# A change to a kernel

A Trainium2 kernel in raw Bass. Each change is traced through the code before it is run; then its result is given, and at the end why.

## The inputs

From the reference program:

~~~python
kernel_name = 'mk_cond_resid_d2_seqx_r8_0d1b16'
~~~

The reference program's inputs, by name, type and shape:

~~~text
x: float32 [8, 128, 512]
itok_Bx16_0_63: int32 [8, 16]
itok_B_207_1644: int32 [8]
itok_B_0_7: int32 [8]
L0_cond_Wq: float32 [4096, 512]
L0_cond_Wk: float32 [1024, 512]
L0_cond_Wv: float32 [1024, 512]
L0_cond_Wo: float32 [512, 4096]
L0_cond_q_norm_w: float32 [128]
L0_cond_k_norm_w: float32 [128]
L0_cond_k_cache: float32 [64, 32, 8, 128]
L0_cond_v_cache: float32 [64, 32, 8, 128]
L1_cond_W: float32 [512, 512]
L1_cond_Wr: float32 [8, 512]
L1_cond_A: float32 [8, 16, 512]
L1_cond_B: float32 [8, 512, 16]
~~~

## The kernel

This version passes the check below. Parts that the changes do not touch are left out, as marked.

~~~python
from contextlib import ExitStack
import numpy as np
import concourse.bass as bass
from concourse import mybir
F32 = mybir.dt.float32
F32R = mybir.dt.float32r
BF16 = mybir.dt.bfloat16
I32 = mybir.dt.int32
U32 = mybir.dt.uint32
ALU = mybir.AluOpType
ACT = mybir.ActivationFunctionType
AX_X = mybir.AxisListType.X
P = 128
B = 8
S = 128
HID = 512
D = 128
HALF = D // 2
HK = 8
REP = 4
HQ = HK * REP
PAGES, PSIZE, NPP = 64, 32, 16
L = PSIZE * NPP
KEYS = L + S
# ... lines 25 to 27 left out
KC = HID // P
QW = REP * D
WW = QW + 2 * D
NH = REP + 1
G = HK * B
# ... lines 33 to 38 stand in the diff
LANG_BIAS = 5.0
LORA_SCALING = 32.0 / 16.0
THETA = 10000.0
C_INVF = 0
C_IDENT = C_INVF + HALF
C_EXPERT = C_IDENT + P
C_ROW = C_EXPERT + E
C_SLOT = C_ROW + 1
C_END = C_SLOT + 1
I_BLOCK = 0
I_LEN = I_BLOCK + B * CT
I_LANG = I_LEN + B
I_END = I_LANG + B
TWO_PI = 2.0 * np.pi
TWO_PI_A = 6.28125
TWO_PI_B = float(np.float32(int((TWO_PI - TWO_PI_A) * 2**20) / 2**20))
TWO_PI_C = float(np.float32(TWO_PI - TWO_PI_A - TWO_PI_B))
PI_BELOW = 3.1415925
UNITS = ["O", "T0", "Q", "T1", "Y", "T2", "QT", "KTC", "KV", "KTN", "T3", "TN"]
NU = len(UNITS)
NBANK = 4
TURN_X = {(6, "Q"): 0, (6, "KV"): 1, (7, "Q"): 2, (7, "QT"): 3, (7, "KTC"): 4, (7, "KTN"): 5, (7, "KV"): 6}
def attention_lora(nc, xT, x, wqkv, wo, kv, normw, kpos, consts, ints, w1, wB, out):
    with ExitStack() as ctx:
        def sb(name, shape, dt=F32):
            return ctx.enter_context(nc.sbuf_tensor(name, shape, dt))
        def sem(name):
            return ctx.enter_context(nc.semaphore(name))
        xt_hi, xt_lo = sb("xt_hi", [P, KC, B * S], F32R), sb("xt_lo", [P, KC, B * S], F32R)
        w_raw = sb("w_raw", [P, KC * WW])
        w_hi, w_lo = sb("w_hi", [P, KC * WW], F32R), sb("w_lo", [P, KC * WW], F32R)
        wo_raw = sb("wo_raw", [P, REP * HID])
        wo_hi, wo_lo = sb("wo_hi", [P, REP * HID], F32R), sb("wo_lo", [P, REP * HID], F32R)
        kv_raw = sb("kv_raw", [P, 2, CT, 2 * D])
        y = sb("y", [P, B, HID])
        mask = sb("mask", [P, B, KEYS], BF16)
        cos = sb("cos", [P, B, HALF])
        sin = sb("sin", [P, B, D])
        cst = sb("cst", [P, C_END])
        cin = sb("cin", [P, I_END], I32)
        nw = sb("nw", [P, NH, D])
        raw = sb("raw", [P, 2, WW])
        wr = sb("wr", [P, NH, D])
        u = sb("u", [P, NH, D])
        rot = sb("rot", [P, NH, D])
        m2 = sb("m2", [P, NH, D])
        qt_hi, qt_lo = sb("qt_hi", [P, QW], F32R), sb("qt_lo", [P, QW], F32R)
        kt_hi, kt_lo = sb("kt_hi", [P, KEYS], F32R), sb("kt_lo", [P, KEYS], F32R)
# ... lines 87 to 93 stand in the diff
        recip = sb("recip", [P, 2, REP])
# ... lines 95 to 97 left out
        mhalf = sb("mhalf", [P, NH])
        pos = sb("pos", [P, B])
# ... lines 100 to 105 stand in the diff
        logits = sb("logits", [P, B, E])
        top = sb("top", [P, B, 8])
        topi = sb("topi", [P, B, 8], U32)
        topf = sb("topf", [P, B, 2])
        gd = sb("gd", [P, B])
        ge = sb("ge", [P, B])
        gs = sb("gs", [P, B])
        gw = sb("gw", [P, 2, B])
        gate = sb("gate", [P, 2, B, E])
        ident = cst[:, C_IDENT:C_IDENT + P]
        wh = w_hi[:].rearrange("p (k n) -> p k n", k=KC)
        wl = w_lo[:].rearrange("p (k n) -> p k n", k=KC)
        wrw = w_raw[:].rearrange("p (k n) -> p k n", k=KC)
# ... lines 119 to 140 stand in the diff
        def has(i, off):
            return not isinstance(i, int) or 0 <= i + off < G
        def wait(eng, s, i, off, per=1, nth=None):
            add = off * per + (per if nth is None else nth)
            if isinstance(i, int):
                if i + off >= 0:
                    eng.wait_ge(s, i * per + add)
            else:
                eng.wait_ge(s, (i if per == 1 else i * per) + add)
# ... lines 150 to 154 left out
        def bank(unit):
            return ps_w[:, UNITS.index(unit) % NBANK, :]
# ... lines 157 to 162 stand in the diff
            n = UNITS.index(unit)
            while True:
                n -= NBANK
                if n < 0:
                    n, b = n + NU, b - 1
                if b < -2:
                    return
                s, per, nth, off = FREES[UNITS[n]]
                if turned(i, b, UNITS[n]) is not None:
                    pe.wait_ge(d_xlo, B + turned(i, b, UNITS[n]) + 1)
                    return
                if has(i, b + off):
                    wait(pe, s, i, b + off, per, nth)
                    return
# ... lines 177 to 183 stand in the diff
            for k, (a_hi, a_lo, b_hi, b_lo) in enumerate(pairs):
                if before is not None:
                    before(k)
                nc.tensor.matmul(out_ap, a_hi, b_hi, start=start and k == 0, stop=False)
# ... lines 188 to 213 stand in the diff
                sp.wait_ge(d_wolo, h * 4)
                sp.dma_start(wo_raw[:], wo[h]).then_inc(s_woraw, 16)
            with sp.Fori(1, HK) as h:
                next_weights(h)
            sp.wait_ge(d_wlo, HK * SPLITS)
            sp.dma_start(w_raw[:, 0:KC * WL], w1[:, :]).then_inc(s_wraw, 16)
            sp.wait_ge(d_wolo, HK * 4)
# ... lines 221 to 229 stand in the diff
            def gather(b):
                pool.wait_ge(d_rows, 1)
                nc.gpsimd.tensor_scalar(rows[:, b % B, :], rows[:, b % B, :], float(PAGES * PSIZE), None,
                                        ALU.add).then_inc(p_rows, 1)
# ... lines 234 to 283 left out
                gather_dma(0, b)
# ... lines 285 to 291 stand in the diff
            with pool.Fori(B, G - B, B) as i:
# ... lines 293 to 297 left out
        def _(act):
            def split_w(k0, k1, c0, c1):
                nc.scalar.activation(wh[:, k0:k1, c0:c1], wrw[:, k0:k1, c0:c1], ACT.Copy).then_inc(a_whi, 1)
            def split_wo(h):
# ... lines 302 to 310 stand in the diff
                    act.wait_ge(pe_xt, c + 1)
                    nc.scalar.activation(xt_hi[:, :, c * S:(c + 1) * S], bank(unit).rearrange("p (k s) -> p k s", k=KC),
                                         ACT.Copy).then_inc(a_xhi, 1)
            def step(i, b):
# ... lines 315 to 323 left out
                def probs(h):
                    wait(act, pe_t, i, b, 4, h + 1)
                    nc.scalar.activation(pt_hi[:, 0:CT, h, :], bank(f"T{h}").rearrange("p (t q) -> p t q", t=CT),
                                         ACT.Copy).then_inc(a_pt, 1)
                def query_weights(k):
                    if has(i, B):
                        if k == 0:
# ... lines 331 to 336 stand in the diff
                        act.wait_ge(s_woraw, i * 2 + 16)
# ... lines 338 to 351 left out
                if has(i, b):
                    exps(0)
                    norm(0)
                    exps(1)
# ... lines 356 to 365 stand in the diff
                    norm(2)
                if b == 1:
                    output_weights(2)
# ... lines 369 to 374 stand in the diff
                    output_weights(3)
                if b == B - 3:
                    query_weights(0)
                if b == B - 2 and has(i, B):
# ... lines 379 to 389 stand in the diff
                    norm(3)
                if b == 0:
# ... lines 392 to 402 stand in the diff
                    wait(act, pe_qt, i, g1)
                    nc.scalar.activation(qt_hi[:], bank("QT"), ACT.Copy).then_inc(a_qt, 1)
# ... lines 405 to 410 left out
                if has(i, b):
# ... lines 412 to 418 stand in the diff
                act.wait_ge(s_w0[k], 16)
                split_w(k, k + 1, 0, QW)
            split_w(0, KC // 2, QW, WW)
            split_w(KC // 2, KC, QW, WW)
            act.wait_ge(d_ang, 1)
            ang = ps[:, 0, 0:B * HALF].rearrange("p (b d) -> p b d", b=B)
# ... lines 425 to 430 stand in the diff
                for b in range(B):
# ... lines 432 to 456 stand in the diff
                return nc.vector.tensor_tensor(out_ap, full, hi.bitcast(F32), ALU.subtract)
            def split_w(k0, k1, c0, c1):
                low(wl[:, k0:k1, c0:c1], wrw[:, k0:k1, c0:c1], wh[:, k0:k1, c0:c1]).then_inc(d_wlo, 1)
            def split_wo(i, h):
                dve.wait_ge(a_wohi, (i >> 1) + (h + 1))
# ... lines 462 to 471 stand in the diff
                    dve.wait_ge(a_xhi, B + c + 1)
                    low(xt_lo[:, :, c * S:(c + 1) * S], bank(unit).rearrange("p (k s) -> p k s", k=KC),
                        xt_hi[:, :, c * S:(c + 1) * S]).then_inc(d_xlo, 1)
            def step(i, b):
# ... lines 476 to 494 left out
                def query_weights(k):
                    if has(i, B):
                        dve.wait_ge(a_whi, next_split(i, k))
                        split_w(k, k + 1, 0, QW)
                def key_value_weights(c):
# ... lines 500 to 505 stand in the diff
                    over_sum(0)
                if has(i, g1):
# ... lines 508 to 513 stand in the diff
                    query_weights(2)
                if has(i, b):
# ... lines 516 to 524 stand in the diff
                    wait(dve, p_wr, i, g1)
                    wait(dve, d_ss, i, g1)
# ... lines 527 to 530 left out
                if has(i, g1):
                    wait(dve, d_u, i, g1)
# ... lines 533 to 538 stand in the diff
                    split_wo(i, 2)
# ... lines 540 to 543 left out
                if b == B - 3:
                    query_weights(0)
                if b == B - 2:
# ... lines 547 to 558 stand in the diff
                    nc.vector.tensor_tensor(yb, bank("Y"), yb, ALU.add).then_inc(d_y, 1)
                if b == 0:
# ... lines 561 to 571 stand in the diff
                    wait(dve, a_qt, i, g1)
                    low(qt_lo[:], bank("QT"), qt_hi[:]).then_inc(d_qt, 1)
# ... lines 574 to 585 left out
            def tab(ins):
                ins.then_inc(d_gate, 1)
                n_tab[0] += 1
                dve.wait_ge(d_gate, n_tab[0])
# ... lines 590 to 601 left out
            tab(nc.vector.tensor_tensor(ang, cst[:, C_INVF:C_INVF + HALF].unsqueeze(1).to_broadcast([P, B, HALF]),
# ... lines 603 to 689 stand in the diff
                c = turned(i, b, unit)
# ... lines 691 to 693 left out
                wait_bank(pe, i, b, unit)
# ... lines 695 to 700 stand in the diff
                def scores(h):
# ... lines 702 to 710 left out
                    for n, (a, c) in enumerate(((qh, kt_hi), (qh, kt_lo), (ql, kt_hi))):
                        for half in range(2):
# ... lines 713 to 718 stand in the diff
                    for t in range(CT):
                        last = nc.tensor.transpose(bank(f"T{h}")[:, t * S:(t + 1) * S], ps[:, h, t * P:(t + 1) * P], ident)
                    last.then_inc(pe_t, 1)
# ... lines 722 to 727 stand in the diff
                    wait_bank(pe, i, b, "O")
                    three_passes(bank("O"), [(v_hi[:, t, :], v_lo[:, t, :],
# ... lines 730 to 735 stand in the diff
                if has(i, g2):
                    if isinstance(i, int) and i == 0:
                        pe.wait_ge(d_xlo, min(g2, B - 1) + 1)
# ... lines 739 to 761 left out
                if has(i, g1):
# ... lines 763 to 769 left out
                    for t in range(CT):
                        last = nc.tensor.transpose(bank("KTC")[:, t * P:(t + 1) * P], kv_raw[:, g1 % 2, t, 0:D], ident)
# ... lines 772 to 777 stand in the diff
                    if g2 == B:
                        pe.wait_ge(d_wlo, next_split(i, SPLITS - 1))
                    wait_bank(pe, i, b, "KV")
# ... lines 781 to 789 stand in the diff
                    wait_bank(pe, i, b, "TN")
                    for h in range(REP):
                        last = nc.tensor.transpose(bank("TN")[:, h * S:(h + 1) * S], ps[:, h, L:KEYS], ident)
# ... lines 793 to 797 left out
            with pe.Fori(B, G - B, B) as i:
                for b in range(B):
# ... lines 800 to 850 stand in the diff
    from concourse.bass_utils import run_bass_kernel_spmd as _run
# ... lines 852 to 856 left out
    xT = x.transpose(2, 0, 1).reshape(KC, P, 2, B * S // 2).transpose(2, 1, 0, 3).reshape(2, P, -1)
# ... lines 858 to 871 left out
    kpos = np.empty((P, KEYS), np.float32)
# ... lines 873 to 888 left out
~~~

## The check

Each version is built for the chip and then run in the instruction-level simulator with its race detector on. The run must end, and the outputs must be finite and agree with the reference within bounds. A version can fail by a data race, a semaphore race, a deadlock, NaN or inf, wrong values, a read of memory that it has not written, or a refusal by the build. The simulator fills memory that was never written with NaN and refuses most reads of bytes that still belong to an earlier tile.

## Change 1, to the kernel above

~~~diff
--- before.py
+++ after.py
@@ -33,6 +33,8 @@
 E, R = 8, 16
 ER = E * R
 WL = HID + ER + E
+WLH = WL // 2
+HB = B // 2
 SCALE = 1.0 / float(np.sqrt(D))
 NORM_EPS = 1e-6
 MASKED = -1e30
@@ -87,7 +89,6 @@
         v_hi, v_lo = sb("v_hi", [P, KT, D], F32R), sb("v_lo", [P, KT, D], F32R)
         ps = sb("ps", [P, REP, KEYS])
         pt_hi, pt_lo = sb("pt_hi", [P, KT, REP, S], F32R), sb("pt_lo", [P, KT, REP, S], F32R)
-        res = sb("res", [P, 2, HID])
         o_hi, o_lo = sb("o_hi", [P, REP * S], F32R), sb("o_lo", [P, REP * S], F32R)
         negmax = sb("negmax", [P, 2, REP])
         rowsum = sb("rowsum", [P, 2, REP])
@@ -100,6 +101,7 @@
         lenf = sb("lenf", [P, B])
         langf = sb("langf", [P, B])
         halfpi = sb("halfpi", [P, 1])
+        unused = sb("unused", [P, 1])
         blkf = sb("blkf", [P, B, CT])
         rows = sb("rows", [P, B, CT], I32)
         lang_bias = sb("lang_bias", [P, B, E])
@@ -119,22 +121,23 @@
         ps_s = ctx.enter_context(nc.psum_tensor("ps_s", [P, 2, 2, 512], F32))
         ps_w = ctx.enter_context(nc.psum_tensor("ps_w", [P, NBANK, 512], F32))
         s_ints, s_cst, s_tables = sem("ints_landed"), sem("consts_landed"), sem("norms_and_key_numbers_landed")
-        s_x0, s_x1, s_y, s_out = sem("x0_landed"), sem("x1_landed"), sem("y_landed"), [sem("out_stored0"), sem("out_stored1")]
+        s_xt = [sem(f"x_transposed{n}_landed") for n in range(3)]
+        s_y, s_out = [sem("x_first_half_landed"), sem("x_second_half_landed")], sem("out_stored")
         s_w0 = [sem(f"first_wqkv{k}_landed") for k in range(KC)]
         s_wraw, s_woraw = sem("wqkv_landed"), sem("wo_landed")
         s_kv = [sem("kv0_landed"), sem("kv1_landed")]
         pe_q, pe_kv, pe_qt, pe_ktc, pe_ktn = sem("pe_q"), sem("pe_kv"), sem("pe_qt"), sem("pe_ktc"), sem("pe_ktn")
         pe_s, pe_t, pe_tn, pe_o, pe_y = sem("pe_s"), sem("pe_t"), sem("pe_tn"), sem("pe_o"), sem("pe_y")
-        pe_xt, pe_ar, pe_ht, pe_out = sem("pe_xt"), sem("pe_ar"), sem("pe_ht"), sem("pe_out")
+        pe_xt, pe_base, pe_ar, pe_ht, pe_out = sem("pe_xt"), sem("pe_base"), sem("pe_ar"), sem("pe_ht"), sem("pe_out")
         a_xhi, a_whi, a_wohi = sem("a_xhi"), sem("a_whi"), sem("a_wohi")
         a_sincos, a_exp, a_q, a_kv, a_sq = sem("a_sincos"), sem("a_exp"), sem("a_q"), sem("a_kv"), sem("a_sq")
         a_qt, a_ktc, a_ktn, a_pt, a_norm, a_o = sem("a_qt"), sem("a_ktc"), sem("a_ktn"), sem("a_pt"), sem("a_norm"), sem("a_o")
-        a_h, a_ge, a_ht = sem("a_h"), sem("a_ge"), sem("a_ht")
+        a_table, a_h, a_ge, a_ht = sem("a_table"), sem("a_h"), sem("a_ge"), sem("a_ht")
         d_tab, d_xlo, d_wlo, d_wolo, d_rows = sem("d_tab"), sem("d_xlo"), sem("d_wlo"), sem("d_wolo"), sem("d_rows")
-        d_mask, d_ang, d_ss, d_u, d_m2 = sem("d_mask"), sem("d_ang"), sem("d_ss"), sem("d_u"), sem("d_m2")
+        d_mask, d_bias, d_ang, d_ss, d_u, d_m2 = sem("d_mask"), sem("d_bias"), sem("d_ang"), sem("d_ss"), sem("d_u"), sem("d_m2")
         d_qt, d_ktc, d_ktn, d_max, d_pt = sem("d_qt"), sem("d_ktc"), sem("d_ktn"), sem("d_max"), sem("d_pt")
         d_recip, d_olo, d_y = sem("d_recip"), sem("d_olo"), sem("d_y")
-        d_gate, d_lg, d_gd, d_hg, d_ht, d_fin = sem("d_gate"), sem("d_lg"), sem("d_gd"), sem("d_hg"), sem("d_ht"), sem("d_fin")
+        d_base, d_gate, d_lg, d_gd, d_hg, d_ht, d_fin = sem("d_base"), sem("d_gate"), sem("d_lg"), sem("d_gd"), sem("d_hg"), sem("d_ht"), sem("d_fin")
         d_mark, p_mark = sem("d_mark"), sem("p_mark")
         p_init, p_ms, p_rstd, p_wr, p_m1, p_rot = sem("p_init"), sem("p_ms"), sem("p_rstd"), sem("p_wr"), sem("p_m1"), sem("p_rot")
         p_vhi, p_v, p_rows = sem("p_vhi"), sem("p_v"), sem("p_rows")
@@ -157,6 +160,10 @@
         FREES = {"O": (d_olo, 1, 1, -1), "T0": (d_pt, 5, 1, 0), "Q": (a_q, 1, 1, 2), "T1": (d_pt, 5, 2, 0),
                  "QT": (d_qt, 1, 1, 1), "KTC": (d_ktc, 1, 1, 1), "KTN": (d_ktn, 1, 1, 1), "Y": (d_y, 1, 1, -1),
                  "T2": (d_pt, 5, 3, 0), "KV": (a_kv, 1, 1, 2), "T3": (d_pt, 5, 4, 0), "TN": (d_pt, 5, 5, 0)}
+        def first_steps_x(i, b):
+            if not isinstance(i, int) or i > 0 or b < -1 or b > 3:
+                return ()
+            return (2, 3) if b < 0 else (b + 4,)
         def turned(i, b, unit):
             return TURN_X.get((b, unit)) if isinstance(i, int) and i == G - B else None
         def wait_bank(pe, i, b, unit):
@@ -177,7 +184,6 @@
         def next_split(i, k):
             return (i >> 3) * SPLITS + (SPLITS + k + 1)
         SPLITS = KC + 2
-        LAST_TURN = 3
         def three_passes(out_ap, pairs, start=True, stop=True, before=None):
             n = len(pairs)
             last = None
@@ -188,26 +194,41 @@
                 nc.tensor.matmul(out_ap, a_hi, b_lo, start=False, stop=False)
                 last = nc.tensor.matmul(out_ap, a_lo, b_hi, start=False, stop=stop and k == n - 1)
             return last
+        def last_step(i, b):
+            return isinstance(i, int) and i == G - B and b == B
+        def base_banks(b):
+            if b == B - 1:
+                return [(ps_s[:, 1, 0, :], slice(0, HID))]
+            return [(ps_s[:, b % 2, 1, 0:HID - WLH], slice(WLH, HID)), (ps_s[:, b % 2, 0, 0:WLH], slice(0, WLH))]
         def expert_bank(b):
-            return ps_s[:, b % 2, b // 2 % 2, 0:ER + E]
+            return ps_s[:, b % 2, 1, HID - WLH:WLH]
         def result_bank(b):
-            n = b % 6
-            return ps_w[:, 2 + n, :] if n < 2 else ps_s[:, n % 2, (n - 2) // 2, :]
+            return ps_w[:, 2 + b % 2, :] if b < HB + 2 else ps_s[:, 0, b % 2, :]
+        kpos_stage = raw[:, 1, 0:KEYS]
+        def xt_stage(half, c0, c1):
+            return y[:, half * HB:(half + 1) * HB, :].rearrange("p b h -> p (b h)").rearrange(
+                "p (k n) -> p k n", k=KC)[:, :, c0 * S:c1 * S]
         hflat = ps[:].rearrange("p h k -> p (h k)")
         block = ctx.enter_context(nc.Block())
         @block.sync
         def _(sp):
+            def x_transposed(n, half, c0, c1):
+                sp.dma_start(xt_stage(half, c0, c1), xT[half].rearrange("p (k n) -> p k n", k=KC)[:, :, c0 * S:c1 * S]
+                             ).then_inc(s_xt[n], 16)
             sp.dma_start(cin[:], ints[:, :]).then_inc(s_ints, 16)
             sp.dma_start(cst[:], consts[:, :]).then_inc(s_cst, 16)
-            sp.dma_start(y[:, 0:B // 2, :].rearrange("p b h -> p (b h)"), xT[0]).then_inc(s_x0, 16)
+            x_transposed(0, 0, 0, 2)
             for k in range(KC):
                 sp.dma_start(wrw[:, k, :], wqkv[0].rearrange("p (k n) -> p k n", k=KC)[:, k, :]).then_inc(s_w0[k], 16)
+            sp.dma_start(kpos_stage, kpos[:, :]).then_inc(s_tables, 16)
             sp.dma_start(nw[:].rearrange("p h d -> p (h d)"), normw[:, :]).then_inc(s_tables, 16)
-            sp.dma_start(rot[:].rearrange("p h d -> p (h d)"), kpos[:, :]).then_inc(s_tables, 16)
-            sp.dma_start(y[:, B // 2:B, :].rearrange("p b h -> p (b h)"), xT[1]).then_inc(s_x1, 16)
+            x_transposed(1, 0, 2, 4)
+            x_transposed(2, 1, 0, 4)
             sp.dma_start(wo_raw[:], wo[0]).then_inc(s_woraw, 16)
-            sp.wait_ge(d_xlo, B)
-            sp.dma_start(y[:], x.rearrange("b s h -> s b h")).then_inc(s_y, 16)
+            for half in range(2):
+                sp.wait_ge(d_xlo, (half + 1) * HB)
+                sp.dma_start(y[:, half * HB:(half + 1) * HB, :], x[half * HB:(half + 1) * HB].rearrange("b s h -> s b h")
+                             ).then_inc(s_y[half], 16)
             def next_weights(h):
                 sp.wait_ge(d_wlo, h * SPLITS)
                 sp.dma_start(w_raw[:], wqkv[h]).then_inc(s_wraw, 16)
@@ -221,9 +242,8 @@
             sp.dma_start(wo_raw[:, 0:HID], wB[:, :]).then_inc(s_woraw, 16)
             for b in range(B):
                 sp.wait_ge(d_fin, b + 1)
-                sp.dma_start(out[b], res[:, b % 2, :]).then_inc(s_out[b % 2], 16)
-            for stored in s_out:
-                sp.wait_ge(stored, 16 * B // 2)
+                sp.dma_start(out[b], y[:, b, :]).then_inc(s_out, 16)
+            sp.wait_ge(s_out, 16 * B)
         @block.gpsimd
         def _(pool):
             nc.gpsimd.memset(mhalf[:], -0.5).then_inc(p_init, 1)
@@ -285,7 +305,6 @@
             pool.wait_ge(s_tables, 32)
             pool.wait_ge(a_sincos, 2)
             pool.wait_ge(d_tab, 1)
-            pool.wait_ge(d_mask, B)
             pool.wait_ge(p_init, 1)
             for b in range(-2, B):
                 step(0, b)
@@ -302,9 +321,16 @@
                 c = slice(h * HID, (h + 1) * HID)
                 nc.scalar.activation(wo_hi[:, c], wo_raw[:, c], ACT.Copy).then_inc(a_wohi, 1)
             def split_x(b):
-                half, c = b // (B // 2), b % (B // 2)
-                src = y[:, half * (B // 2):(half + 1) * (B // 2), :].rearrange("p b h -> p (b h)").rearrange("p (k n) -> p k n", k=KC)
-                nc.scalar.activation(xt_hi[:, :, b * S:(b + 1) * S], src[:, :, c * S:(c + 1) * S], ACT.Copy).then_inc(a_xhi, 1)
+                half, c = b // HB, b % HB
+                if b == 0 or b == 2 or b == HB:
+                    act.wait_ge(s_xt[(b > 0) + (b > 2)], 16)
+                nc.scalar.activation(xt_hi[:, :, b * S:(b + 1) * S], xt_stage(half, c, c + 1), ACT.Copy).then_inc(a_xhi, 1)
+            def expert_products(b):
+                act.wait_ge(pe_ar, b + 1)
+                act.wait_ge(d_lg, b + 1)
+                if b < B - 1:
+                    act.wait_ge(d_base, 2 * b + 1)
+                nc.scalar.activation(hflat[:, b * ER:(b + 1) * ER], expert_bank(b)[:, 0:ER], ACT.Copy).then_inc(a_h, 1)
             def turn_x(i, b, unit):
                 c = turned(i, b, unit)
                 if c is not None:
@@ -331,6 +357,13 @@
                             wait(act, pe_q, i, B - 1)
                             act.wait_ge(s_wraw, i * 2 + 16)
                         split_w(k, k + 1, 0, QW)
+                def second_layer_weights(n):
+                    if last_head:
+                        k = (b - (B - 2)) * 2 + n
+                        if k == 0:
+                            wait(act, pe_kv, i, B - 1)
+                            act.wait_ge(s_wraw, 16 * HK)
+                        nc.scalar.activation(w_hi[:, k * WL:(k + 1) * WL], w_raw[:, k * WL:(k + 1) * WL], ACT.Copy).then_inc(a_whi, 1)
                 def output_weights(h):
                     if h == 0:
                         wait(act, pe_y, i, -1)
@@ -356,10 +389,18 @@
                     norm(1)
                 if b == B - 2:
                     query_weights(3)
+                if last_step(i, b):
+                    expert_products(0)
                 if has(i, b - 1):
                     wait(act, pe_o, i, b - 1)
                     wait(act, pe_y, i, b - 2)
                     nc.scalar.activation(o_hi[:], bank("O"), ACT.Copy).then_inc(a_o, 1)
+                if last_step(i, b):
+                    act.wait_ge(pe_s, 4 * G)
+                    act.wait_ge(s_woraw, 16 * (HK + 1))
+                    nc.scalar.activation(kt_hi[:, 0:HID], wo_raw[:, 0:HID], ACT.Copy).then_inc(a_wohi, 1)
+                    expert_products(1)
+                    expert_products(2)
                 if has(i, b):
                     probs(0)
                     exps(2)
@@ -369,6 +410,8 @@
                 if has(i, g2):
                     wait(act, pe_q, i, g2)
                     wait(act, d_u, i, g2 - 2)
+                    if isinstance(i, int) and i == 0 and g2 == 1:
+                        act.wait_ge(d_mask, B)
                     nc.scalar.activation(raw[:, g2 % 2, 0:QW], bank("Q"), ACT.Copy).then_inc(a_q, 1)
                 turn_x(i, b, "Q")
                 if b == 1:
@@ -379,11 +422,10 @@
                     wait(act, pe_kv, i, B - 1)
                     split_w(0, KC // 2, QW, WW)
                     split_w(KC // 2, KC, QW, WW)
-                if isinstance(i, int) and i == 0 and b <= 0:
-                    for c in (b * 2 + 6, b * 2 + 7):
-                        if c == B // 2:
-                            act.wait_ge(s_x1, 16)
-                        split_x(c)
+                if b in (B - 2, B - 1):
+                    second_layer_weights(0)
+                for c in first_steps_x(i, b):
+                    split_x(c)
                 if has(i, b):
                     probs(1)
                     exps(3)
@@ -392,11 +434,8 @@
                     output_weights(0)
                 if b == B - 3:
                     query_weights(1)
-                if b == B - 2 and last_head:
-                    wait(act, pe_kv, i, B - 1)
-                    act.wait_ge(s_wraw, 16 * HK)
-                    for k in range(KC):
-                        nc.scalar.activation(w_hi[:, k * WL:(k + 1) * WL], w_raw[:, k * WL:(k + 1) * WL], ACT.Copy).then_inc(a_whi, 1)
+                if b in (B - 2, B - 1):
+                    second_layer_weights(1)
                 if has(i, b):
                     probs(2)
                 if has(i, g1):
@@ -412,7 +451,8 @@
                     probs(3)
                     wait(act, pe_tn, i, b)
                     nc.scalar.activation(pt_hi[:, CT, :, :].rearrange("p h q -> p (h q)"), bank("TN"), ACT.Copy).then_inc(a_pt, 1)
-            act.wait_ge(s_x0, 16)
+            act.wait_ge(p_init, 1)
+            nc.scalar.activation(unused[:], mhalf[:, 0:1], ACT.Sin).then_inc(a_table, 1)
             split_x(0)
             split_x(1)
             for k in range(KC):
@@ -425,6 +465,8 @@
             absang = ps[:, 1, 0:B * HALF].rearrange("p (b d) -> p b d", b=B)
             nc.scalar.activation(sin[:, :, 0:HALF], ang, ACT.Sin).then_inc(a_sincos, 1)
             nc.scalar.activation(cos[:], absang, ACT.Sin, bias=halfpi[:, 0:1], scale=-1.0).then_inc(a_sincos, 1)
+            act.wait_ge(a_table, 1)
+            nc.scalar.activation(unused[:], mhalf[:, 0:1], ACT.Exp).then_inc(a_table, 1)
             for b in range(-2, B):
                 step(0, b)
             with act.Fori(B, G - B, B) as i:
@@ -432,25 +474,22 @@
                     step(i, b)
             for b in range(B + 1):
                 step(G - B, b)
-            act.wait_ge(s_woraw, 16 * (HK + 1))
-            act.wait_ge(pe_y, G)
-            nc.scalar.activation(wo_hi[:, 0:HID], wo_raw[:, 0:HID], ACT.Copy).then_inc(a_wohi, 1)
-            def expert_products(b):
-                act.wait_ge(pe_ar, b + 1)
-                act.wait_ge(d_lg, b + 1)
-                nc.scalar.activation(hflat[:, b * ER:(b + 1) * ER], expert_bank(b)[:, 0:ER], ACT.Copy).then_inc(a_h, 1)
-            for b in range(B - 1):
-                expert_products(b)
-                if b == LAST_TURN:
-                    act.wait_ge(pe_xt, B)
-                    nc.scalar.activation(xt_hi[:, :, (B - 1) * S:B * S], ps_w[:, 0, :].rearrange("p (k s) -> p k s", k=KC),
-                                         ACT.Copy).then_inc(a_xhi, 1)
-            expert_products(B - 1)
-            act.wait_ge(d_gd, 1)
-            nc.scalar.activation(ge[:], gd[:], ACT.Exp).then_inc(a_ge, 1)
-            for c in range(2):
+            def second_expert(c):
+                act.wait_ge(d_gd, c + 1)
+                nc.scalar.activation(ge[:, c * HB:(c + 1) * HB], gd[:, c * HB:(c + 1) * HB], ACT.Exp).then_inc(a_ge, 1)
+            def gated(c):
                 act.wait_ge(pe_ht, c + 1)
                 nc.scalar.activation(pt_hi[:, c, :, :].rearrange("p h q -> p (h q)"), ps_w[:, c, :], ACT.Copy).then_inc(a_ht, 1)
+            expert_products(3)
+            act.wait_ge(pe_xt, B)
+            nc.scalar.activation(xt_hi[:, :, (B - 1) * S:B * S], ps_w[:, 0, :].rearrange("p (k s) -> p k s", k=KC),
+                                 ACT.Copy).then_inc(a_xhi, 1)
+            second_expert(0)
+            for b in range(HB, B):
+                expert_products(b)
+            gated(0)
+            second_expert(1)
+            gated(1)
         @block.vector
         def _(dve):
             def low(out_ap, full, hi):
@@ -462,10 +501,22 @@
                 c = slice(h * HID, (h + 1) * HID)
                 low(wo_lo[:, c], wo_raw[:, c], wo_hi[:, c]).then_inc(d_wolo, 1)
             def split_x(b):
-                half, c = b // (B // 2), b % (B // 2)
-                src = y[:, half * (B // 2):(half + 1) * (B // 2), :].rearrange("p b h -> p (b h)").rearrange("p (k n) -> p k n", k=KC)
+                half, c = b // HB, b % HB
                 dve.wait_ge(a_xhi, b + 1)
-                low(xt_lo[:, :, b * S:(b + 1) * S], src[:, :, c * S:(c + 1) * S], xt_hi[:, :, b * S:(b + 1) * S]).then_inc(d_xlo, 1)
+                low(xt_lo[:, :, b * S:(b + 1) * S], xt_stage(half, c, c + 1), xt_hi[:, :, b * S:(b + 1) * S]).then_inc(d_xlo, 1)
+            def masks(b0, b1):
+                for b in range(b0, b1):
+                    nc.vector.tensor_scalar(mask[:, b, :], kpos_stage, lenf[:, b:b + 1], MASKED, ALU.is_ge,
+                                            ALU.mult).then_inc(d_mask, 1)
+            def biased(b):
+                dve.wait_ge(pe_ar, b + 1)
+                nc.vector.tensor_tensor(logits[:, b, :], expert_bank(b)[:, ER:ER + E], lang_bias[:, b, :],
+                                        ALU.add).then_inc(d_lg, 1)
+            def add_base(b):
+                if b == B - 1:
+                    dve.wait_ge(pe_base, 1)
+                for product, cols in base_banks(b):
+                    nc.vector.tensor_tensor(y[:, b, cols], product, y[:, b, cols], ALU.add).then_inc(d_base, 1)
             def turn_x(i, b, unit):
                 c = turned(i, b, unit)
                 if c is not None:
@@ -500,6 +551,15 @@
                     if has(i, B):
                         dve.wait_ge(a_whi, next_split(i, KC + c))
                         split_w(c * KC // 2, (c + 1) * KC // 2, QW, WW)
+                def second_layer_weights(n):
+                    if last_head:
+                        k = (b - (B - 2)) * 2 + n
+                        dve.wait_ge(a_whi, SPLITS * HK + k + 1)
+                        c = slice(k * WL, (k + 1) * WL)
+                        low(w_lo[:, c], w_raw[:, c], w_hi[:, c]).then_inc(d_wlo, 1)
+                first_group = isinstance(i, int) and i == 0 and b == -2
+                if isinstance(i, int) and i == 0 and b == 0:
+                    dve.wait_ge(d_mask, B)
                 if has(i, b):
                     rowmax(0)
                     rowmax(1)
@@ -508,6 +568,9 @@
                     wait(dve, a_sq, i, g1)
                     wait(dve, p_rstd, i, g1 - 1)
                     nc.vector.tensor_reduce(sumsq[:], u[:], AX_X, ALU.add).then_inc(d_ss, 1)
+                if first_group:
+                    dve.wait_ge(s_tables, 32)
+                    masks(0, B - 2)
                 if b == 1:
                     split_wo(i, 1)
                 if b == B - 2:
@@ -516,9 +579,19 @@
                     over_sum(1)
                 if b == B - 2:
                     query_weights(3)
+                if last_step(i, b):
+                    dve.wait_ge(d_bias, B)
+                    biased(0)
+                    add_base(0)
                 if has(i, b - 1):
                     wait(dve, a_o, i, b - 1)
                     low(o_lo[:], bank("O"), o_hi[:]).then_inc(d_olo, 1)
+                if last_step(i, b):
+                    dve.wait_ge(a_wohi, 4 * HK + 1)
+                    low(kt_lo[:, 0:HID], wo_raw[:, 0:HID], kt_hi[:, 0:HID]).then_inc(d_wolo, 1)
+                    for c in (1, 2):
+                        biased(c)
+                        add_base(c)
                 if has(i, b):
                     rowmax(2)
                 if has(i, g1):
@@ -533,6 +606,8 @@
                     wait(dve, p_rot, i, g1 - 1, 2)
                     nc.vector.tensor_tensor(m2[:], u[:], sin[:, g1 % B, :].unsqueeze(1).to_broadcast([P, NH, D]),
                                             ALU.mult).then_inc(d_m2, 1)
+                if first_group:
+                    masks(B - 2, B)
                 if has(i, b):
                     probs(0)
                 if b == 1:
@@ -547,12 +622,15 @@
                     key_value_weights(0)
                     key_value_weights(1)
                 turn_x(i, b, "Q")
-                if isinstance(i, int) and i == 0 and b <= 0:
-                    for c in (b * 2 + 6, b * 2 + 7):
-                        split_x(c)
+                if b in (B - 2, B - 1):
+                    second_layer_weights(0)
+                for c in first_steps_x(i, b):
+                    split_x(c)
                 if has(i, b):
                     probs(1)
                     over_sum(3)
+                if isinstance(i, int) and i == 0 and b > 0 and (b - 1) % HB == 0:
+                    dve.wait_ge(s_y[(b - 1) // HB], 16)
                 if has(i, b - 1):
                     wait(dve, pe_y, i, b - 1)
                     yb = y[:, (b - 1) % B, :]
@@ -561,11 +639,8 @@
                     split_wo(i, 0)
                 if b == B - 3:
                     query_weights(1)
-                if b == B - 2 and last_head:
-                    for k in range(KC):
-                        dve.wait_ge(a_whi, SPLITS * HK + k + 1)
-                        c = slice(k * WL, (k + 1) * WL)
-                        low(w_lo[:, c], w_raw[:, c], w_hi[:, c]).then_inc(d_wlo, 1)
+                if b in (B - 2, B - 1):
+                    second_layer_weights(1)
                 if has(i, b):
                     probs(2)
                 if has(i, g1):
@@ -603,87 +678,93 @@
                                         pos[:].unsqueeze(2).to_broadcast([P, B, HALF]), ALU.mult))
             tab(nc.vector.tensor_scalar(whole, ang, float(1.0 / TWO_PI), None, ALU.mult))
             tab(nc.vector.tensor_copy(turns, whole))
-            for part in (TWO_PI_A, TWO_PI_B, TWO_PI_C):
+            def less_turns(part):
                 tab(nc.vector.scalar_tensor_tensor(out=ang, in0=turns, scalar=-part, in1=ang, op0=ALU.mult, op1=ALU.add))
-            tab(nc.vector.tensor_scalar(ang, ang, PI_BELOW, -PI_BELOW, ALU.min, ALU.max))
-            nc.vector.scalar_tensor_tensor(out=absang, in0=ang, scalar=-1.0, in1=ang, op0=ALU.mult, op1=ALU.max).then_inc(d_ang, 1)
+            def query_weights(k):
+                dve.wait_ge(a_whi, k + 1)
+                split_w(k, k + 1, 0, QW)
             split_x(0)
             split_x(1)
-            for k in range(KC):
-                dve.wait_ge(a_whi, k + 1)
-                split_w(k, k + 1, 0, QW)
+            less_turns(TWO_PI_A)
+            query_weights(0)
+            less_turns(TWO_PI_B)
+            query_weights(1)
+            less_turns(TWO_PI_C)
+            query_weights(2)
+            tab(nc.vector.tensor_scalar(ang, ang, PI_BELOW, -PI_BELOW, ALU.min, ALU.max))
+            query_weights(3)
             for c in range(2):
                 dve.wait_ge(a_whi, KC + c + 1)
                 split_w(c * KC // 2, (c + 1) * KC // 2, QW, WW)
+            nc.vector.scalar_tensor_tensor(out=absang, in0=ang, scalar=-1.0, in1=ang, op0=ALU.mult, op1=ALU.max).then_inc(d_ang, 1)
+            tab(nc.vector.tensor_copy(langf[:], cin[:, I_LANG:I_END]))
+            for b in range(B):
+                nc.vector.tensor_scalar(lang_bias[:, b, :], cst[:, C_EXPERT:C_ROW], langf[:, b:b + 1], LANG_BIAS,
+                                        ALU.is_equal, ALU.mult).then_inc(d_bias, 1)
             dve.wait_ge(a_sincos, 2)
             nc.vector.tensor_scalar(sin[:, :, HALF:D], sin[:, :, 0:HALF], -1.0, None, ALU.mult).then_inc(d_tab, 1)
-            dve.wait_ge(s_tables, 32)
-            for b in range(B):
-                nc.vector.tensor_scalar(mask[:, b, :], rot[:].rearrange("p h d -> p (h d)"), lenf[:, b:b + 1], MASKED, ALU.is_ge,
-                                        ALU.mult).then_inc(d_mask, 1)
-            tab(nc.vector.tensor_copy(langf[:], cin[:, I_LANG:I_END]))
             dve.wait_ge(d_tab, 1)
-            dve.wait_ge(d_mask, B)
             for b in range(-2, B):
-                if b == 1:
-                    dve.wait_ge(s_y, 16)
                 step(0, b)
             with dve.Fori(B, G - B, B) as i:
                 for b in range(B):
                     step(i, b)
             for b in range(B + 1):
                 step(G - B, b)
-            for b in range(B):
-                nc.vector.tensor_scalar(lang_bias[:, b, :], cst[:, C_EXPERT:C_ROW], langf[:, b:b + 1], LANG_BIAS,
-                                        ALU.is_equal, ALU.mult).then_inc(d_mask, 1)
-            dve.wait_ge(d_mask, 2 * B)
-            dve.wait_ge(a_wohi, 4 * HK + 1)
-            low(wo_lo[:, 0:HID], wo_raw[:, 0:HID], wo_hi[:, 0:HID]).then_inc(d_wolo, 1)
-            def biased(b):
-                dve.wait_ge(pe_ar, b + 1)
-                nc.vector.tensor_tensor(logits[:, b, :], expert_bank(b)[:, ER:ER + E], lang_bias[:, b, :],
-                                        ALU.add).then_inc(d_lg, 1)
-            for b in range(B - 1):
-                biased(b)
-                if b == LAST_TURN:
-                    dve.wait_ge(a_xhi, 2 * B)
-                    low(xt_lo[:, :, (B - 1) * S:B * S], ps_w[:, 0, :].rearrange("p (k s) -> p k s", k=KC),
-                        xt_hi[:, :, (B - 1) * S:B * S]).then_inc(d_xlo, 1)
-            biased(B - 1)
-            n_tab2 = n_tab[0]
-            for b in range(B):
-                dve.wait_ge(d_lg, b + 1)
-                nc.vector.max(out=top[:, b, :], in_=logits[:, b, :]).then_inc(d_gate, 1)
-            for b in range(B):
-                dve.wait_ge(d_gate, n_tab2 + b + 1)
-                nc.vector.max_index(out=topi[:, b, :], in_max=top[:, b, :], in_values=logits[:, b, :]).then_inc(d_gate, 1)
-            n_tab[0] = n_tab2 + 2 * B
-            dve.wait_ge(d_gate, n_tab[0])
-            nc.vector.tensor_tensor(gd[:].unsqueeze(2), top[:, :, 1:2], top[:, :, 0:1], ALU.subtract).then_inc(d_gd, 1)
-            tab(nc.vector.tensor_copy(topf[:], topi[:, :, 0:2]))
-            dve.wait_ge(a_ge, 1)
-            tab(nc.vector.tensor_scalar(gs[:], ge[:], 1.0, None, ALU.add))
-            tab(nc.vector.reciprocal(gd[:], gs[:]))
-            tab(nc.vector.tensor_scalar(gw[:, 0, :], gd[:], LORA_SCALING, None, ALU.mult))
-            tab(nc.vector.tensor_tensor(gw[:, 1, :], gw[:, 0, :], ge[:], ALU.mult))
-            for c in range(2):
-                tab(nc.vector.tensor_tensor(gate[:, c, :, :], cst[:, C_EXPERT:C_ROW].unsqueeze(1).to_broadcast([P, B, E]),
-                                            topf[:, :, c:c + 1].to_broadcast([P, B, E]), ALU.is_equal))
-                tab(nc.vector.tensor_tensor(gate[:, c, :, :], gate[:, c, :, :], gw[:, c, :].unsqueeze(2).to_broadcast([P, B, E]), ALU.mult))
-            tab(nc.vector.tensor_tensor(gate[:, 0, :, :], gate[:, 0, :, :], gate[:, 1, :, :], ALU.add))
-            dve.wait_ge(a_h, B)
-            hh = hflat[:, 0:B * ER].rearrange("p (e r) -> p e r", r=R)
-            nc.vector.tensor_tensor(hh, hh, gate[:, 0, :, :].rearrange("p b e -> p (b e)").unsqueeze(2).to_broadcast([P, B * E, R]),
-                                    ALU.mult).then_inc(d_hg, 1)
-            for c in range(2):
+            def gates(c):
+                half = slice(c * HB, (c + 1) * HB)
+                for b in range(c * HB, (c + 1) * HB):
+                    dve.wait_ge(d_lg, b + 1)
+                    nc.vector.max(out=top[:, b, :], in_=logits[:, b, :]).then_inc(d_gate, 1)
+                n_tab[0] += HB
+                dve.wait_ge(d_gate, n_tab[0])
+                for b in range(c * HB, (c + 1) * HB):
+                    nc.vector.max_index(out=topi[:, b, :], in_max=top[:, b, :], in_values=logits[:, b, :]).then_inc(d_gate, 1)
+                nc.vector.tensor_tensor(gd[:, half].unsqueeze(2), top[:, half, 1:2], top[:, half, 0:1], ALU.subtract).then_inc(d_gd, 1)
+                n_tab[0] += HB
+                dve.wait_ge(d_gate, n_tab[0])
+                tab(nc.vector.tensor_copy(topf[:, half, :], topi[:, half, 0:2]))
+                for n in range(2):
+                    tab(nc.vector.tensor_tensor(gate[:, n, half, :], cst[:, C_EXPERT:C_ROW].unsqueeze(1).to_broadcast([P, HB, E]),
+                                                topf[:, half, n:n + 1].to_broadcast([P, HB, E]), ALU.is_equal))
+                dve.wait_ge(a_ge, c + 1)
+                tab(nc.vector.tensor_scalar(gs[:, half], ge[:, half], 1.0, None, ALU.add))
+                tab(nc.vector.reciprocal(gd[:, half], gs[:, half]))
+                tab(nc.vector.tensor_scalar(gw[:, 0, half], gd[:, half], LORA_SCALING, None, ALU.mult))
+                tab(nc.vector.tensor_tensor(gw[:, 1, half], gw[:, 0, half], ge[:, half], ALU.mult))
+                for n in range(2):
+                    tab(nc.vector.tensor_tensor(gate[:, n, half, :], gate[:, n, half, :],
+                                                gw[:, n, half].unsqueeze(2).to_broadcast([P, HB, E]), ALU.mult))
+                tab(nc.vector.tensor_tensor(gate[:, 0, half, :], gate[:, 0, half, :], gate[:, 1, half, :], ALU.add))
+                dve.wait_ge(a_h, (c + 1) * HB)
+                hh = hflat[:, c * HB * ER:(c + 1) * HB * ER].rearrange("p (e r) -> p e r", r=R)
+                nc.vector.tensor_tensor(hh, hh, gate[:, 0, half, :].rearrange("p b e -> p (b e)").unsqueeze(2).to_broadcast([P, HB * E, R]),
+                                        ALU.mult).then_inc(d_hg, 1)
+            def gated(c):
                 dve.wait_ge(a_ht, c + 1)
                 low(pt_lo[:, c, :, :].rearrange("p h q -> p (h q)"), ps_w[:, c, :],
                     pt_hi[:, c, :, :].rearrange("p h q -> p (h q)")).then_inc(d_ht, 1)
-            for b in range(B):
+            def add_experts(b):
                 dve.wait_ge(pe_out, b + 1)
-                if b >= 2:
-                    dve.wait_ge(s_out[b % 2], 16 * (b // 2))
-                nc.vector.tensor_tensor(res[:, b % 2, :], result_bank(b), y[:, b, :], ALU.add).then_inc(d_fin, 1)
+                nc.vector.tensor_tensor(y[:, b, :], result_bank(b), y[:, b, :], ALU.add).then_inc(d_fin, 1)
+            biased(3)
+            add_base(3)
+            dve.wait_ge(a_xhi, 2 * B)
+            low(xt_lo[:, :, (B - 1) * S:B * S], ps_w[:, 0, :].rearrange("p (k s) -> p k s", k=KC),
+                xt_hi[:, :, (B - 1) * S:B * S]).then_inc(d_xlo, 1)
+            gates(0)
+            for b in range(HB, B - 1):
+                biased(b)
+                add_base(b)
+            biased(B - 1)
+            gated(0)
+            gates(1)
+            add_base(B - 1)
+            for b in range(HB // 2):
+                add_experts(b)
+            gated(1)
+            for b in range(HB // 2, B):
+                add_experts(b)
         @block.tensor
         def _(pe):
             def turn_x(i, b, unit):
@@ -695,6 +776,28 @@
                 for k in range(KC):
                     last = nc.tensor.transpose(bank(unit)[:, k * S:(k + 1) * S], y[:, c, k * P:(k + 1) * P], ident)
                 last.then_inc(pe_xt, 1)
+            w1h = w_hi[:, 0:KC * WL].rearrange("p (k n) -> p k n", k=KC)
+            w1l = w_lo[:, 0:KC * WL].rearrange("p (k n) -> p k n", k=KC)
+            def x_tiles(b, c0, c1):
+                return [(xt_hi[:, k, b * S:(b + 1) * S], xt_lo[:, k, b * S:(b + 1) * S], w1h[:, k, c0:c1], w1l[:, k, c0:c1])
+                        for k in range(KC)]
+            def free_second_layer(b):
+                pe.wait_ge(d_xlo, B + b + 1)
+                if b < 2:
+                    pe.wait_ge(d_max, 4 * G - 1 + b)
+                else:
+                    pe.wait_ge(a_h, b - 1)
+                    pe.wait_ge(d_base, 2 * (b - 1))
+            def second_layer(b):
+                if b == 0:
+                    pe.wait_ge(d_wlo, SPLITS * HK + KC)
+                free_second_layer(b)
+                for k, (a_hi, a_lo, b_hi, b_lo) in enumerate(x_tiles(b, 0, WL)):
+                    for n, (a, w) in enumerate(((a_hi, b_hi), (a_hi, b_lo), (a_lo, b_hi))):
+                        for half in range(2):
+                            last = nc.tensor.matmul(ps_s[:, b % 2, half, 0:WLH], a, w[:, half * WLH:(half + 1) * WLH],
+                                                    start=k == 0 and n == 0, stop=k == KC - 1 and n == 2)
+                last.then_inc(pe_ar, 1)
             def step(i, b):
                 g1, g2 = b + 1, b + 2
                 tok = slice(g2 % B * S, (g2 % B + 1) * S)
@@ -713,6 +816,10 @@
                             last = nc.tensor.matmul(ps_s[:, h % 2, half, 0:KH], a, c[:, half * KH:(half + 1) * KH],
                                                     start=n == 0, stop=n == 2)
                     last.then_inc(pe_s, 1)
+                first_keys = isinstance(i, int) and i == 0 and b == -1
+                def turn_new_keys():
+                    wait_bank(pe, i, b, "KTN")
+                    nc.tensor.transpose(bank("KTN")[:, 0:S], rot[:, REP, :], ident).then_inc(pe_ktn, 1)
                 def turn_probs(h):
                     wait(pe, a_norm, i, b, 4, h + 1)
                     wait_bank(pe, i, b, f"T{h}")
@@ -722,6 +829,8 @@
                 if has(i, b):
                     scores(0)
                     scores(1)
+                if last_step(i, b):
+                    second_layer(0)
                 if has(i, b - 1):
                     wait(pe, d_pt, i, b - 1, 5)
                     wait(pe, p_v, i, b - 1, 2)
@@ -730,6 +839,9 @@
                                               pt_hi[:, t, :, :].rearrange("p h q -> p (h q)"),
                                               pt_lo[:, t, :, :].rearrange("p h q -> p (h q)")) for t in range(KT)]
                                  ).then_inc(pe_o, 1)
+                if last_step(i, b):
+                    second_layer(1)
+                    second_layer(2)
                 if has(i, b):
                     scores(2)
                     turn_probs(0)
@@ -772,6 +884,8 @@
                     last.then_inc(pe_ktc, 1)
                 turn_x(i, b, "QT")
                 turn_x(i, b, "KTC")
+                if first_keys:
+                    turn_new_keys()
                 if has(i, g2):
                     if b == -2:
                         pe.wait_ge(d_wlo, SPLITS)
@@ -781,9 +895,8 @@
                     three_passes(bank("KV")[:, 0:2 * D], [(xt_hi[:, k, tok], xt_lo[:, k, tok], wh[:, k, QW:WW], wl[:, k, QW:WW])
                                                           for k in range(KC)]).then_inc(pe_kv, 1)
                 turn_x(i, b, "KV")
-                if has(i, g1):
-                    wait_bank(pe, i, b, "KTN")
-                    nc.tensor.transpose(bank("KTN")[:, 0:S], rot[:, REP, :], ident).then_inc(pe_ktn, 1)
+                if has(i, g1) and not first_keys:
+                    turn_new_keys()
                 turn_x(i, b, "KTN")
                 if has(i, b):
                     turn_probs(3)
@@ -800,51 +913,38 @@
                     step(i, b)
             for b in range(B + 1):
                 step(G - B, b)
-            w1h = w_hi[:, 0:KC * WL].rearrange("p (k n) -> p k n", k=KC)
-            w1l = w_lo[:, 0:KC * WL].rearrange("p (k n) -> p k n", k=KC)
-            def x_tiles(b, c0, c1):
-                return [(xt_hi[:, k, b * S:(b + 1) * S], xt_lo[:, k, b * S:(b + 1) * S], w1h[:, k, c0:c1], w1l[:, k, c0:c1])
-                        for k in range(KC)]
-            def expert_products(b):
-                pe.wait_ge(d_xlo, B + b + 1)
-                if b >= NBANK:
-                    pe.wait_ge(a_h, b - NBANK + 1)
-                three_passes(expert_bank(b), x_tiles(b, HID, WL)).then_inc(pe_ar, 1)
-            def base(b):
-                if b >= 6:
-                    pe.wait_ge(d_fin, b - 6 + 1)
-                three_passes(result_bank(b), x_tiles(b, 0, HID), stop=False)
-            def lora(b):
-                pe.wait_ge(d_ht, b // NBANK + 1)
-                c, j = b // 4, b % 4
-                three_passes(result_bank(b), [(pt_hi[:, c, j, :], pt_lo[:, c, j, :], wo_hi[:, 0:HID], wo_lo[:, 0:HID])],
-                             start=False).then_inc(pe_out, 1)
-            pe.wait_ge(d_wlo, SPLITS * HK + KC)
-            pe.wait_ge(d_max, 4 * G)
-            for b in range(LAST_TURN + 1):
-                expert_products(b)
+            second_layer(3)
             pe.wait_ge(d_y, G)
             for k in range(KC):
                 last = nc.tensor.transpose(ps_w[:, 0, k * S:(k + 1) * S], y[:, B - 1, k * P:(k + 1) * P], ident)
             last.then_inc(pe_xt, 1)
-            for b in range(LAST_TURN + 1, B - 1):
-                expert_products(b)
-            base(0)
-            expert_products(B - 1)
-            base(1)
-            pe.wait_ge(a_h, B)
-            for b in range(2, 6):
-                base(b)
-            pe.wait_ge(d_hg, 1)
-            for c in range(2):
-                for j in range(4):
-                    b = 4 * c + j
+            for b in range(HB, B - 1):
+                second_layer(b)
+            free_second_layer(B - 1)
+            three_passes(expert_bank(B - 1), x_tiles(B - 1, HID, WL)).then_inc(pe_ar, 1)
+            def turn_gated(c):
+                pe.wait_ge(d_hg, c + 1)
+                for j in range(HB):
+                    b = c * HB + j
                     last = nc.tensor.transpose(ps_w[:, c, j * S:(j + 1) * S], hflat[:, b * ER:(b + 1) * ER], ident)
                 last.then_inc(pe_ht, 1)
+            def lora(b):
+                c, j = b // HB, b % HB
+                if j == 0:
+                    pe.wait_ge(d_ht, c + 1)
+                if 2 <= b < HB + 2:
+                    pe.wait_ge(d_fin, b - 1)
+                if b == HB + 2:
+                    pe.wait_ge(d_base, 2 * B - 1)
+                three_passes(result_bank(b), [(pt_hi[:, c, j, :], pt_lo[:, c, j, :], kt_hi[:, 0:HID], kt_lo[:, 0:HID])]
+                             ).then_inc(pe_out, 1)
+            turn_gated(0)
+            three_passes(base_banks(B - 1)[0][0], x_tiles(B - 1, 0, HID)).then_inc(pe_base, 1)
             pe.wait_ge(d_wolo, 4 * HK + 1)
-            for b in range(B):
-                if b >= 6:
-                    base(b)
+            lora(0)
+            lora(1)
+            turn_gated(1)
+            for b in range(2, B):
                 lora(b)
 def kernel(**inputs):
     import concourse.bacc as _bacc
~~~

### Trace

1. Hunks in order.
- `WLH = 324` (`WL = 648`), `HB = 4`; `res` removed, `unused` added.
- New semaphores `s_xt[0..2]`, `s_y[0..1]`, one `s_out`, `pe_base`, `a_table`, `d_bias`, `d_base`.
- New `first_steps_x`, `last_step`, `base_banks`; `expert_bank` and `result_bank` remapped; `kpos_stage = raw[:, 1, 0:KEYS]`.
- SP: xT in three DMAs, kpos into `raw`, `y` reloaded in halves, stores from `y`.
- Pool: `pool.wait_ge(d_mask, B)` removed.
- ACT: `split_x` waits, `expert_products`, `second_layer_weights`, wB copied into `kt_hi`, dummy Sin/Exp, new tail.
- DVE: `masks` inside step -2, `biased`, `add_base`, `kt_lo`, reordered prologue, `gates(c)`, `add_experts` in place on `y`.
- PE: `second_layer`, `turn_new_keys` moved for b=-1, new tail.

2. Staging of x. DMA 0 brings sequences 0,1, DMA 1 brings 2,3, DMA 2 brings 4..7. `s_xt[(b > 0) + (b > 2)]` gives 0, 1, 2 for b = 0, 2, 4. `first_steps_x`: steps -2 and -1 both return `(2, 3)` unless excluded; `b < -1` excludes -2, so step -1 splits 2,3, and steps 0..3 split 4..7. `d_xlo` counts 1..8 in sequence order. PE at step b needs `d_xlo >= g2+1`: step 2 needs sequence 4 (step 0), step 5 needs 7 (step 3). SP reloads half 0 at `d_xlo >= 4`, half 1 at 8; each DVE split waits `a_xhi`, so ACT's read is done too. DVE waits `s_y[0]` at b=1 and `s_y[1]` at b=5, ahead of the first add into `y[:, 0]` and `y[:, 4]`. Closed.

3. kpos in `raw[:, 1, 0:640]` (`WW = 768`, fits). `masks` follows `dve.wait_ge(s_tables, 32)`. ACT overwrites `raw[:, 1]` at g2=1 behind `act.wait_ge(d_mask, B)`; all 8 masks are issued in DVE step -2. The masks no longer touch `rot`, so Pool's removed wait guarded nothing left in the printed lines. DVE waits `d_mask, B` at step 0 before `rowmax`; the mask's reader is left out.

4. Prologue. `low` and `absang` follow `tab` waits on `ang`. `lang_bias` is read behind `dve.wait_ge(d_bias, B)`. `unused` is written twice, ordered by `act.wait_ge(a_table, 1)`; `mhalf` is read behind `p_init >= 1`. Sin of -0.5 is finite.

5. `turn_new_keys` at b=-1 moves ahead of KV. KTN is unit 9, bank 1; KV is unit 8, bank 0. `wait_bank` for KTN reaches Q at b=-1, `a_q >= 2`, which ACT gives after `pe_q` and `d_mask >= 8`. No cycle through KV appears.

6. Second-layer weights. `SPLITS*HK = 48`; k = 0,1 at b=6, k = 2,3 at b=7; `a_whi` 49..52 and `d_wlo` 49..52. PE waits `d_wlo >= 52` at b=0. The counts agree.

7. `second_layer` banks. Half 0 holds columns 0..323, half 1 holds 324..647; `HID - WLH = 188`, so base columns 324..511 lie in half 1 `[0:188]`, experts in `[188:324]`, 136 = ER+E wide. Each half is its own bank, `start` at k=0,n=0. `d_max >= 255+b` (255, 256) frees `ps_s[0]`, `ps_s[1]`. For b>=2, `a_h >= b-1` and `d_base >= 2(b-1)` cover b-2; ACT's copy waited `d_lg`, covering `biased`. For b=7: `a_h >= 6`, `d_base >= 12` free `ps_s[1]`. Bank sharing between ACT and DVE: `expert_products` waits `d_lg >= b+1` and `d_base >= 2b+1`, the half-1 read, listed first in `base_banks`. For b=7 the base sits in `ps_s[:, 1, 0]`, another bank. Closed.

8. `hflat` writes into `ps` during step 8. `expert_products(0)` writes columns 0..127, `ps[:, 0, 0:128]`; b=4 reaches `ps[:, 0, 512:640]`, read by TN of group 63. PE's `pe_ar` matmul comes later in PE program order than those transposes, and the Trainium skill ("TensorE: Matmul & The Clock Gate") states matmuls complete in program order. Likewise `kt_hi[:, 0:HID]` is overwritten after `pe_s >= 256`; ACT's own earlier `kt_hi` writes precede the scores, and `kt_lo` follows `a_wohi >= 33`. `s_woraw` reaches 16·9 after `d_wolo >= 32`. Closed.

9. Deadlock in step 8? PE: `second_layer(0)`, O, `second_layer(1)`, `(2)`, then Y. ACT `expert_products(0)` needs `pe_ar 1`, `d_lg 1`, `d_base 1`, given by DVE's `biased(0)`, `add_base(0)`. O's bank wait reaches KV at b=7, turned as c=6, `d_xlo >= 15`, given in step 7. `second_layer(2)` needs `a_h 1`, `d_base 2`. Tail: PE `second_layer(4)` needs `d_xlo 13`, `a_h 3`, `d_base 6`; DVE `gates(0)` needs `a_ge 1`, ACT gives it after `d_gd 1`, and `a_h 4`. `gates(1)` needs `a_ge 2`, after ACT `gated(0)` (`pe_ht 1`, from `d_hg 1`) and `a_h 8`. `turn_gated(1)` needs `d_hg 2`; `lora(2)` needs `d_fin 1`, `lora(4)` `d_ht 2`. Each is met without a cycle.

10. `add_base(b)` writes `y[:, b]`. Its last earlier accesses: DVE's attention add, then PE's transpose `turn_x`, which waits on that add (lines left out), then `pe_ar b+1` behind `d_xlo >= B+b+1`, waited in `biased(b)`. For b=7 `pe_base` follows. Ordered.

11. `add_experts(b)` reads and writes `y[:, b, :]`, last written by `add_base(b)` on DVE. Is completion of that write known? Its only wait is `pe_out >= b+1`. For b<7, DVE never waits on `d_base`, yet the chain runs through PE: `free_second_layer(7)` waits `d_base >= 12`, covering b=0..5 before any `lora`. `lora(6)` waits `d_base >= 2B-1 = 15`: 14 increments from b=0..6 plus one from b=7, covering `add_base(6)` and `add_base(7)`. Closed by that line.

12. Result banks. b=0..5 use `ps_w[2+b%2]`, reuse guarded by `d_fin >= b-1`; b=6,7 use `ps_s[:, 0, 0]`, `ps_s[:, 0, 1]`, last read by `add_base(6)` (`d_base 15`) and by ACT's `expert_products(6)`, covered by `d_hg 2` behind `a_h >= 8`. First use of banks 2,3: bank 2 last held Q/QT/T3, bank 3 TN, bank 0 Y(63) and O; O waited `d_pt` full, the `y[7]` transpose waits `d_y >= G`. Bank 1 (T0, KTN turn c=5) is freed by `d_xlo 15`. `turn_gated(0)` into bank 0 follows `d_xlo 16`. Base 7 into `ps_s[:, 1, 0]` follows `d_base 12`; ACT meanwhile reads half 1 only.

13. `gates(c)`. The subtract reads `top` after the first `d_gate` wait. `reciprocal` rewrites `gd[:, half]` after `a_ge >= c+1`, which chains through `d_gd`. `n_tab` rises by 4 twice, matching eight increments. Stores wait `d_fin >= b+1`; only the total `16*B` of `s_out` is waited.

14. Dtype. `kt_hi`, `kt_lo` are F32R like `wo_hi`; moving width 324 and 136 are even and within one bank. SBUF shrinks.

15. Weighing. No certain fault appears. The riskiest new access is the in-place `add_experts` on `y` after `add_base` on the same engine, closed by `pe.wait_ge(d_base, 2 * B - 1)` and `d_base >= 12`; next come the `raw` slot-1 reuse, closed by `act.wait_ge(d_mask, B)`. Residual risk lies in left-out waits around the moved prologue and masks. The forecast is a pass.

Verdict before the run: it passes the check (chance of passing: 66 in 100).

### Result

The version passed the check.

## Why change 1 passed

A near version failed with a data race:

~~~text
PsumBankConflict: PSUM bank conflict (core 0): Activation READ(ps_s) and the earlier DVE READ(ps_s) both use PSUM bank 1, partitions 0-31, and nothing orders them: the earlier instruction is DVE instruction #1732 and engine Activation is only synchronized with DVE instructions through #1730.
Prior Instruction I-4123 : DVE TensorTensor out=[dt.float32@y_set+324:[[4096, 128], [1, 188]]] in=[dt.float32@ps_s_set+512:[[2048, 128], [1, 188]], dt.float32@y_set+324:[[4096, 128], [1, 188]]] op=AluOpType.add  update:S[d_base]++1
[cut]
~~~

From that version to this one:

~~~diff
--- before.py
+++ after.py
@@ -200,5 +200,5 @@
             if b == B - 1:
                 return [(ps_s[:, 1, 0, :], slice(0, HID))]
-            return [(ps_s[:, b % 2, 0, 0:WLH], slice(0, WLH)), (ps_s[:, b % 2, 1, 0:HID - WLH], slice(WLH, HID))]
+            return [(ps_s[:, b % 2, 1, 0:HID - WLH], slice(WLH, HID)), (ps_s[:, b % 2, 0, 0:WLH], slice(0, WLH))]
         def expert_bank(b):
             return ps_s[:, b % 2, 1, HID - WLH:WLH]
@@ -329,4 +329,6 @@
                 act.wait_ge(pe_ar, b + 1)
                 act.wait_ge(d_lg, b + 1)
+                if b < B - 1:
+                    act.wait_ge(d_base, 2 * b + 1)
                 nc.scalar.activation(hflat[:, b * ER:(b + 1) * ER], expert_bank(b)[:, 0:ER], ACT.Copy).then_inc(a_h, 1)
             def turn_x(i, b, unit):
~~~

The most fragile place is half 1 of `ps_s` in the new second layer. With `WLH` = 324, `second_layer` puts base columns 324..511 in `ps_s[:, b % 2, 1, 0:HID - WLH]` (188 wide) and the expert columns in `HID - WLH:WLH` of the same bank. ACT and DVE both read that bank.

The rule is from the Trainium skill, "PSUM — Partial Sum Buffer": two engines on one bank and quadrant collide, even read against read on disjoint columns, and colliding readers mostly get wrong data. The message agrees.

In the near version `expert_products` waited on `pe_ar` and `d_lg` alone. The message names `I-4123`, a DVE add of 188 columns at `ps_s_set+512` into `y_set+324`: `add_base(0)` reading half 1. ACT was synchronized through #1730, likely `biased(0)`, and #1732 is two later, as that version read half 0 first. The ACT read is likely `expert_products(0)`.

Here `act.wait_ge(d_base, 2 * b + 1)` closes it. `base_banks` now lists half 1 first, so the counts 1, 3, ..., 13 mark exactly those reads. For b = 7 the base lies in `ps_s[:, 1, 0, :]`, another bank.

The original kernel kept only expert columns in `expert_bank`, so `d_lg` covered DVE's one read. Behaviour on the chip: not run.

The trace in hindsight. Step 7 decided it: it named the ACT/DVE bank sharing, the wait `d_base >= 2b+1` and the order in `base_banks`.

Step 2 says "steps -2 and -1 both return `(2, 3)` unless excluded"; step -2 returns `()`, as the step then corrects. Step 8's "PE's `pe_ar` matmul comes later" than TN of group 63 holds as traced. Step 5 is wrong that `wait_bank` for KTN "reaches Q at b=-1, `a_q >= 2`": Q is unit 2, in bank 2, while bank 1 holds T0, T2 and KTN. At i = 0, b = -1 none of those gives a wait, so the call returns without one; this is the first use of that bank, and the step's finding of no cycle stands. The counts of steps 6, 7 and 11 recompute: 52, 255 and 256, 12, 15.

Steps 3 and 10 rested on left-out lines (the mask's reader, the wait in `turn_x`); the pass settles those for the simulator alone. Step 15 ranked `add_experts` and `raw` as riskiest and omitted the shared bank, where the near version failed.

To carry over. When a change packs two results into one PSUM bank and ACT and DVE each read a part, list every read of that bank by each engine. Check that the later engine waits on a count marking the other's last read there, even for disjoint columns.
